# A change to a kernel

A Trainium2 kernel in raw Bass. Each change is traced through the code before it is run; then its result is given, and at the end why.

## The inputs

From the reference program:

~~~python
kernel_name = 'mk_gnn_resnorm_d2_gnn_r16_2f83c0'
~~~

The reference program's inputs, by name, type and shape:

~~~text
x: float32 [2500, 128]
src: int32 [82500]
dst: int32 [82500]
edge_attr_100: float32 [82500, 100]
edge_weight: float32 [82500]
L0_gnn_mlp_w1: float32 [6, 100, 128]
L0_gnn_mlp_b1: float32 [6, 128]
L0_gnn_mlp_w2: float32 [6, 128, 128]
L0_gnn_mlp_b2: float32 [6, 128]
L0_gnn_conv_w1: float32 [6, 128, 128]
L0_gnn_conv_w2: float32 [6, 128, 128]
L0_gnn_conv_b2: float32 [6, 128]
L0_gnn_lin_w: float32 [6, 128, 128]
L0_gnn_lin_b: float32 [6, 128]
L1_gnn_W1: float32 [3, 128, 128]
L1_gnn_b1: float32 [3, 128]
L1_gnn_W2: float32 [3, 128, 128]
L1_gnn_b2: float32 [3, 128]
L1_gnn_eps: float32 [3]
~~~

## The kernel

This version passes the check below. Parts that the changes do not touch are left out, as marked.

~~~python
import concourse.bass as bass
from concourse import mybir
from contextlib import ExitStack
import math
P = 128
N = 2500
E = 82500
F = 128
G = 100
L0 = 6
L1 = 3
TPG = 4
GE = TPG * P
M = 3
U = 168
J = U // M
BLK = 125
BLOCKS = -(-N // BLK)
NP_GROUPS = J
NQ_GROUPS = J * (M - 1)
REAL = -(-E // GE)
# ... lines 22 to 24 left out
assert QT <= NQ_GROUPS * TPG
AS, RS = 4, 7
assert J * (M - 1) % RS == 0 and U % AS == 0 and J % 2 == 0
BG = -(-REAL // L0)
BT = BG * TPG
NG = BG * L0
# ... lines 31 to 34 left out
CLEARS, REC_LOADS, REC_RING = 13, 4, 3
REC_STARTS = [c * RT // REC_LOADS for c in range(REC_LOADS + 1)]
REC_MAX = -(-RT // REC_LOADS)
CLEAR_PARTS = 16
# ... lines 39 to 46 stand in the diff
NP = NCH * CH
START_MAX = N
NCOL = N + WIN
AGG = N + PWIN
NB = NP // P
PAD = 2 * TPG
AHEAD = NCH
LEAD = 4
# ... lines 55 to 61 stand in the diff
RANK_CHUNKS = [(b, min(b + RANK_BLOCKS, BLOCKS)) for b in range(0, BLOCKS, RANK_BLOCKS)]
CUTOFF = 10.0
LN2 = math.log(2.0)
XCLAMP = 40.0
LOG_MAX = 50.0
LN_EPS = 1e-5
EW_W1, EW_W2, EW_N = 0, F, 2 * F
ONES_ROW = 96
G1 = 112
NW_CW2, NW_LIN, NW_NEXT, NW_CB2, NW_LB, NW_N = 0, F, 2 * F, 3 * F, 3 * F + 1, 3 * F + 2
GW_W1, GW_W2, GW_B1, GW_B2, GW_EPS, GW_N = 0, F, 2 * F, 2 * F + 1, 2 * F + 2, 2 * F + 3
# ... lines 73 to 79 stand in the diff
def use_of(u):
    return u // M * (M - 1) + u % M - 1
def group_of(use):
    return use // (M - 1) * M + use % (M - 1) + 1
def added_before(step):
    return sum(not permuted(u) for u in range(step - ADD_LAG))
def gathers_of(g):
    return max(0, min(TPG, QT - g * TPG))
def permuted(u):
    return u % M == 0
def gnn_program(nc, xT_d, srcc_d, dst_d, plan_d, ew_d, attr_d, rec_d, edge_w_d, b2_d, first_w_d, node_w_d, gin_w_d,
# ... lines 91 to 94 left out
    perm_d = nc.dram_tensor("permuted", [PT * P, REC], f32, kind="Internal").ap()
    attrp_d = nc.dram_tensor("attr_permuted", [NP_GROUPS, G1, GE], f32, kind="Internal").ap()
    select_d = nc.dram_tensor("src_select", [NP_GROUPS, P, GE], f32, kind="Internal").ap()
    table_d = [nc.dram_tensor(f"node_table{i}", [NP, F], f32, kind="Internal").ap() for i in range(2)]
    with ExitStack() as ctx:
        def sb(name, shape, dt=f32):
            return ctx.enter_context(nc.sbuf_tensor(name, shape, dt))
        def psum(name, n):
            return [ctx.enter_context(nc.psum_tensor(f"{name}{i}", [P, 512], f32)) for i in range(n)]
        def sem(name):
            return ctx.enter_context(nc.semaphore(name))
# ... lines 106 to 120 left out
        edge_w = sb("edge_w", [P, EW_N])
# ... lines 122 to 124 left out
        node_w = sb("node_w", [P, NW_N])
# ... lines 126 to 136 left out
        shift = sb("shift", [P, 1])
        pshift = sb("pshift", [P, 1])
# ... lines 139 to 141 left out
        span_max = sb("span_max", [P, 1])
        span_i = sb("span_i", [P, 1], i32)
        span_s = sb("span_s", [P, 1], i32)
# ... lines 145 to 151 left out
        ends, ends_all, span = (scratch[:, (4 * TPG + 2 * i) * NG:(4 * TPG + min(2 * i + 2, 5)) * NG] for i in range(3))
# ... lines 153 to 179 left out
        low_hot = sb("low_hot", [P, 2, LOW], bf16)
        pair_hot = sb("pair_hot", [P, 2, NB * WIN], bf16)
        upper, ident_16 = low_hot[:, 0, :], low_hot[:, 1, :]
        dst_hot = sb("dst_hot", [P, 2, TPG, WIN], bf16)
        ones_mat = sb("ones_mat", [P, P], bf16)
# ... lines 185 to 190 left out
        most_edges = sb("most_edges", [P, NCH + 1])
        most_edges_i = sb("most_edges_i", [P, 1], i32)
        buffers = sb("buffers", [P, AS + 2, GE])
        attr = buffers[0:G1, 0:AS]
        select = buffers[:, AS:AS + 2]
# ... lines 196 to 202 left out
        assert spare_at + 2 * RT + BLOCKS + 1 <= 5 * GE + 40
# ... lines 204 to 209 left out
        assert NG + EARLY + PT <= GE and 2 * PT <= GE and RS >= NCH + 2
        win_now = sb("win_now", [P, WIN])
        pwin_now = sb("pwin_now", [P, PWIN])
        xc = sb("xc", [P, 2, GE])
        first_w = xc[:, 1, 0:F]
        ex_msg = sb("ex_msg", [P, 4, GE])
        ex, msg = ex_msg[:, 0:2, :], ex_msg[:, 2:4, :]
        stage_one, step_one = ex[:, 0, :], ex[:, 1, :]
# ... lines 218 to 224 left out
        select_hot = xc[:, :, :].rearrange("p b n -> p (b n)").bitcast(bf16).rearrange("p (b n) -> p b n", b=2)[:, :, 0:GE]
        hot = sb("hot", [P, (M - 1) * TPG, WIN])
        phot = sb("phot", [P, TPG, PWIN])
# ... lines 228 to 240 stand in the diff
        ends_reduced, cosine_done, ready = sem("ends_reduced"), sem("cosine_done"), sem("ready")
        length_set, rec_in, perm_clear = sem("length_set"), slot_sems("rec_in", REC_LOADS), sem("perm_clear")
        buckets_set, rank_sum, rank_used = sem("buckets_set"), sem("rank_sum"), sem("rank_used")
# ... lines 244 to 254 left out
        attr_in, rows_in = slot_sems("attr_in", AS), slot_sems("rows_in", RS)
        select_in, node_rows_in = slot_sems("select_in", 2), sem("node_rows_in")
        src_in = sem("src_in")
        mm1_done, log_done, ssp_done = (slot_sems(s) for s in ("mm1_", "log_", "ssp_"))
        mm2_done, msg_done, agg_done, add_done = (slot_sems(s) for s in
                                                            ("mm2_", "msg_", "agg_", "add_"))
        exp_done = sem("exp_done")
# ... lines 262 to 264 left out
        win_set, count_slices = sem("win_set"), sem("count_slices")
        shift_set = sem("shift_set")
# ... lines 267 to 271 left out
        proj_done, proj_copied = sem("proj_done"), sem("proj_copied")
# ... lines 273 to 276 left out
        x_in, h_kept = sem("x_in"), sem("h_kept")
# ... lines 278 to 303 left out
            def did(self, op):
                op.then_inc(self.sem, 1)
                self.n += 1
            def sync(self):
                self.eng.wait_ge(self.sem, self.n)
        class Uses:
# ... lines 310 to 322 left out
            def wait(self, sems, u):
                self.eng.wait_ge(sems[u % M], self.value(u))
            def wait_part(self, t, u):
                self.eng.wait_ge(part_added[t], self.value(u))
            def wait_step(self, sem, u):
                self.eng.wait_ge(sem, self.reg(U, u + 1))
# ... lines 329 to 332 left out
            def wait_attr(self, u):
                self.eng.wait_ge(attr_in[u % AS], self.reg(U // AS, u // AS + 1, 16))
            def wait_select(self, u):
                self.eng.wait_ge(select_in[u // M % 2], self.reg(J // 2, u // M // 2 + 1, 16))
        def wait_rows(eng, done, u):
# ... lines 338 to 342 left out
            eng.wait_ge(rows_in[use % RS], eng.snap(done * (each - absent[0]) + landed))
# ... lines 344 to 360 left out
        def _(sp):
# ... lines 362 to 373 left out
            sp.dma_start(node_w[:, :], node_w_d[0]).then_inc(node_w_in, 16)
# ... lines 375 to 379 left out
            for c in range(REC_LOADS):
                first, end = REC_STARTS[c], REC_STARTS[c + 1]
                if c >= REC_RING:
                    wait_scattered(sp, c - REC_RING)
                sp.dma_start(rec[:, c % REC_RING, 0:end - first, :], rec_d[:, first:end, :]).then_inc(rec_in[c], 16)
# ... lines 385 to 387 left out
            def store_turned(g):
                sp.wait_ge(perm_kept, g + 1)
                sp.dma_start(attrp_d[g], kept_attr[g % KEEP][0:G1, :]).then_inc(perm_stored[g % KEEP], 16)
# ... lines 391 to 402 left out
            K = load_passes(sp)
            def node_rows(half, rows_stored, rows_used):
                sp.wait_ge(table_in, rows_stored)
                sp.wait_ge(mm2_done[(U - 1) % M], rows_used)
                sp.dma_start(table.rearrange("p (b f) -> p b f", f=F), table_blocks[half]).then_inc(node_rows_in, 16)
            def edge_loads(layer):
                half = sp.snap(layer & 1)
                with sp.Fori(0, K) as k:
                    uses = Uses(sp, layer * K + k).ready(-4, 0, 4)
                    for u in range(U):
# ... lines 413 to 420 left out
                        uses.wait(mm1_done, u - AS)
                        if permuted(u):
                            g = u // M
                            sp.dma_start(attr[:, u % AS, :], attrp_d[g]
                                         ).then_inc(attr_in[u % AS], 16)
                            uses.wait(mm2_done, u - 2 * M)
# ... lines 427 to 429 left out
                        else:
                            g = use_of(u)
                            sp.dma_start(attr[:, u % AS, :], attr_d[g]
                                         ).then_inc(attr_in[u % AS], 16)
            with sp.Fori(0, L0) as layer:
                edge_loads(layer)
                with sp.If(layer < L0 - 1):
                    sp.wait_ge(add_done[(U - 1) % M], (layer + 1) * (K * J) + PRIME)
                    edge_weights(layer + 1)
            sp.wait_ge(add_done[(U - 1) % M], L0 * (K * J) + PRIME)
            sp.dma_start(xT, xT_d).then_inc(x_in, 16)
            sp.wait_ge(node_w_in, 16 * (L0 + 1))
            sp.wait_ge(proj_done, (L0 + 1) * NCH)
# ... lines 443 to 447 left out
        def _(pool):
# ... lines 449 to 451 left out
            pool.memset(ones_mat[:, :], 1.0).then_inc(consts_set, 1)
# ... lines 453 to 486 left out
            K = load_passes(pool)
            def gather(layer, half, pair):
                pool.wait_ge(table_in, layer * (16 * NCH) + 16 * NCH)
                pool.sem_inc(gate, 1)
                with pool.Fori(0, K) as k:
                    uses = Uses(pool, layer * K + k)
                    def gather_uses(first, last):
                        for use in range(first, last):
                            uses.wait(msg_done, group_of(use - RS))
# ... lines 496 to 507 left out
            with pool.If(most > COUNT_MAX):
                each = load_each_passes(pool)
                with pool.Fori(0, L1) as g:
                    pool.wait_ge(table_in, g * (16 * NCH) + (L0 + 2) * (16 * NCH))
# ... lines 512 to 523 left out
        def _(pe):
# ... lines 525 to 528 left out
            def project(d, c, m, copied):
                pe.wait_ge(proj_copied, copied)
# ... lines 531 to 540 left out
            for i in range(2 * len(RANK_CHUNKS)):
                first, end = RANK_CHUNKS[i % len(RANK_CHUNKS)]
                if i >= len(ps_rank):
                    pe.wait_ge(rank_used, i + 1 - len(ps_rank))
# ... lines 545 to 561 left out
            K = load_passes(pe)
            def select_rows(uses, u, layer):
# ... lines 564 to 568 left out
                for t in range(TPG):
                    mm = pe.matmul(ps_g[:, t * F:(t + 1) * F], select[:, u // M % 2, t * P:(t + 1) * P],
                                   table[:, bass.ds(starts[t], F)], start=True, stop=True)
                mm.then_inc(select_done, 1)
            def second_product(uses, u, layer):
                if permuted(u):
                    select_rows(uses, u, layer)
                uses.wait(ssp_done, u)
                uses.wait(seeded, u)
                for t in range(TPG):
                    mm = pe.matmul(ps_w[u % 2][:, t * F:(t + 1) * F], hid[:, u % 2, t * P:(t + 1) * P],
                                   edge_w[:, EW_W2:EW_W2 + F], start=False, stop=(t == TPG - 1), skip_group_check=True)
                mm.then_inc(mm2_done[u % M], 1)
            def aggregate(uses, u):
                uses.wait(msg_done, u)
                if u % M == 1:
                    uses.wait_permuted(hot_done, u)
                uses.wait(add_done, u - 1)
                for t in range(TPG):
                    if permuted(u):
                        mm = pe.matmul(ps_a[:, t * PWIN:(t + 1) * PWIN], msg[:, u % 2, t * F:(t + 1) * F], phot[:, t, :],
                                       start=True, stop=True)
                    else:
                        mm = pe.matmul(ps_a[:, 0:WIN], msg[:, u % 2, t * F:(t + 1) * F], hot[:, (u % M - 1) * TPG + t, :],
                                       start=(t == 0), stop=(t == TPG - 1))
                mm.then_inc(agg_done[u % M], 1)
            def count_tile(uses, q):
                j, t = q // TPG, q % TPG
# ... lines 597 to 607 stand in the diff
                pe.matmul(ps_t[0], node_w[:, NW_CW2:NW_CW2 + F], aggT[:, bass.ds(start, CH)],
# ... lines 609 to 618 stand in the diff
                mm.then_inc(proj_done, 1)
            def prime(layer):
                pe.wait_ge(edge_w_in, layer * 32 + 32)
                pe.wait_ge(b1_set, layer + 1)
                pe.wait_ge(h_kept, layer * NCH + 1)
                for j in range(2):
                    for t in range(TPG):
                        mm = pe.matmul(ps_w[j][:, t * F:(t + 1) * F], ones_row[:, :], b2_row[:, :], start=(t == 0),
                                       stop=(t == TPG - 1), skip_group_check=True)
                mm.then_inc(primed, 1)
            def keep_turning(n):
                for i in range(n):
                    pe.matmul(ps_g[:, 0:GE], ones_mat[:, :], still[:, :].broadcast_to([P, GE]), start=True, stop=True)
            def late_chunks(layer, first):
                pe.wait_ge(picked_done, (layer + 1) * (K * J) + PRIME)
                pe.wait_ge(node_w_in, layer * 16 + 16)
                pe.wait_ge(add_done[(U - 1) % M], (layer + 1) * (K * J) + PRIME)
                for c in range(first, NCH + 2):
                    if c < NCH:
                        if c >= first + 2:
                            pe.wait_ge(n_ssp, layer * NCH + c - 1)
                        pe.matmul(ps_h[c % 2][:, :], node_w[:, NW_CW2:NW_CW2 + F], col(aggT, c),
# ... lines 641 to 644 left out
                    if first <= d < NCH:
# ... lines 646 to 648 left out
                        pe.matmul(ps_w[d % 2][:, :], node_w[:, NW_LIN:NW_LIN + F], hid[:, d % 2, :],
                                  start=True, stop=True).then_inc(n_prod2, 1)
                    d = c - 2
                    if d >= first:
                        pe.wait_ge(h_done, layer * NCH + d + 1)
                        project(d, d, node_w[:, NW_NEXT:NW_NEXT + F], layer * NCH + NCH + d + 1)
            pe.wait_ge(early_set, 1)
            with pe.Fori(0, L0) as layer:
                prime(layer)
                with pe.Fori(0, K) as k:
                    uses = Uses(pe, layer * K + k).ready(-1, -5)
                    for i in range(U):
# ... lines 661 to 671 stand in the diff
                        if i - 3 in EARLY_STEP:
                            with pe.If(early_step > 0):
# ... lines 674 to 681 stand in the diff
                                pe.wait_ge(node_w_in, layer * 16 + 16)
                                uses.wait(add_done, i - 1 - ADD_LAG)
                                uses.wait_count(count_added, counted_until(i) - 1)
                                chunk_prod1(pe.snap(early * CH - CH), layer * NCH + early)
                        if i - 2 in EARLY_STEP:
# ... lines 687 to 696 stand in the diff
                    late_chunks(layer, 0)
            def centre(r, c):
                pe.wait_ge(h_done, (r * L1 + L0) * NCH - (NCH - 1 - c) * r)
                if c >= len(ps_dev):
                    pe.wait_ge(ln_done, r * NCH + c + 1 - len(ps_dev))
                pe.matmul(ps_dev[c % len(ps_dev)], centring, col(hT, c), start=True, stop=False)
                pe.matmul(ps_dev[c % len(ps_dev)], centring, col(xT, c), start=False, stop=True).then_inc(ln_dev, 1)
            def variance(r, c):
                pe.wait_ge(ln_sq, r * NCH + c + 1)
                if r:
                    pe.wait_ge(h_done, (r * L1 + L0) * NCH)
                if c >= 2:
                    pe.wait_ge(ln_done, r * NCH + c - 1)
                pe.matmul(ps_w[c % 2][:, :], mean_mat[:, :], lg[:, c % 2, :], start=True, stop=True).then_inc(ln_var, 1)
            def sum_counts(c):
                if c >= 2:
                    pe.wait_ge(total_seen, c - 1)
                pe.matmul(ps_turn[c % 2][:, 0:nodes_in(c)], ones_mat[:, :], counts[:, NB, c * CH:c * CH + nodes_in(c)],
# ... lines 715 to 729 left out
            pe.wait_ge(proj_copied, (L0 + 1) * NCH + 2)
            layer_norm(0)
            def gin_prod1(g, c):
                pe.wait_ge(z_done, g * NCH + c + 1)
                if c >= 2:
                    pe.wait_ge(n_act, (g + L0) * NCH + c - 1)
                pe.matmul(ps_h[c % 2][:, :], gin_w[:, GW_W1:GW_W1 + F], xc[:, c % 2, :],
                          start=True, stop=True).then_inc(n_prod1, 1)
            def gin_prod2(g, c):
                pe.wait_ge(n_act, (g + L0) * NCH + c + 1)
                if c >= 2:
                    pe.wait_ge(h_done, (g + L0) * NCH + c - 1)
                pe.matmul(ps_w[c % 2][:, :], gin_w[:, GW_W2:GW_W2 + F], hid[:, c % 2, :],
                          start=True, stop=True).then_inc(n_prod2, 1)
            def turn(g, c):
# ... lines 745 to 762 left out
            with pe.If(most > COUNT_MAX):
                each = load_each_passes(pe)
                with pe.Fori(0, L1) as g:
                    for c in range(NCH):
                        pe.wait_ge(ln_done, NCH)
                        pe.wait_ge(h_done, g * NCH + L0 * NCH)
# ... lines 769 to 782 left out
            with pe.Else():
# ... lines 784 to 787 left out
                with pe.Fori(0, L1) as g:
                    early, late = range(0, NB - CH // P), range(NB - CH // P, NB)
                    sums(g, 0, 0, early)
                    pe.wait_ge(h_done, (g + L0) * NCH)
# ... lines 792 to 796 left out
                    for c in range(1, NCH + 1):
# ... lines 798 to 805 left out
                        if c < NCH:
                            sums(g, c, 2, range(NB // 2))
                            pe.wait_ge(h_done, (g + L0) * NCH + c)
# ... lines 809 to 821 left out
        def _(act):
            act.preload_act_table_set("natural_log_exp_and_others")
            act.sem_inc(proj_copied, 2)
            for s in log_done + seeded + [picked_done]:
                act.sem_inc(s, PRIME)
            def store(rows_of_chunk, c, copies, half):
                def to(table):
                    act.wait_ge(proj_copied, copies + 2)
# ... lines 830 to 838 left out
            def project(table, d, c, half):
                act.wait_ge(proj_done, table * NCH + d + 1)
                act.copy(stage[:, c, :], ps_t[d % 2]).then_inc(proj_copied, 1)
# ... lines 842 to 850 left out
            for g in range(NP_GROUPS):
# ... lines 852 to 855 left out
                act.copy(kept_select[g % KEEP], ps_w[g % 2][:, :]).then_inc(perm_kept, 1)
            K = load_passes(act)
            def chunk_softplus(done):
                act.wait_ge(n_clamp, done)
                act.activation(step_one, step_one, ACT.Exp).then_inc(n_exp, 1)
                act.wait_ge(n_exp, done)
                act.activation(step_one, step_one, ACT.Ln, bias=half_col[:, :], scale=0.5).then_inc(n_act, 1)
            def chunk_store(c, done, half):
                act.wait_ge(proj_done, done + NCH)
                act.wait_ge(table_in, (done + (NCH - 1)) * 16)
                act.copy(stage_one, ps_t[0]).then_inc(proj_copied, 1)
                store(stage_one, c, done + NCH, half)
            def keep_picked(uses, v):
                uses.wait_permuted(select_done, v)
                uses.wait(msg_done, v - M)
                act.copy(picked, ps_g[:, :]).then_inc(picked_done, 1)
            def seed(uses, v):
                uses.wait(msg_done, v - 2)
                act.copy(ps_w[v % 2][:, :].rearrange("p (t f) -> p t f", f=F),
                         seed_rows[:, :].unsqueeze(1).broadcast_to([P, TPG, F])).then_inc(seeded[v % M], 1)
            def late_chunks(layer, first, next_half):
                for c in range(first, NCH + 2):
                    if c < NCH:
                        act.wait_ge(n_clamp, layer * NCH + c + 1)
                        act.activation(xc[:, c % 2, :], xc[:, c % 2, :], ACT.Exp).then_inc(n_exp, 1)
                        act.wait_ge(n_exp, layer * NCH + c + 1)
                        act.activation(lg[:, c % 2, :], xc[:, c % 2, :], ACT.Ln, bias=half_col[:, :], scale=0.5
# ... lines 883 to 886 left out
            with act.Fori(0, L0) as layer:
                next_half = act.snap((layer + 1) & 1)
                act.wait_ge(primed, layer + 1)
                act.copy(seed_rows[:, :], ps_w[0][:, 0:F]).then_inc(seed_kept, 1)
                act.wait_ge(seed_kept, layer + 1)
                with act.Fori(0, K) as k:
                    uses = Uses(act, layer * K + k)
                    uses.ready(-1, -5)
                    for u in range(U):
# ... lines 896 to 899 left out
                                chunk_softplus(layer * NCH + load_early(act, EARLY_STEP.index(u - 1), 1))
                        if u - 3 in EARLY_STEP:
                            with act.If(early_step > 0):
# ... lines 903 to 918 stand in the diff
                    late_chunks(layer, 0, next_half)
                act.wait_ge(proj_done, layer * NCH + 2 * NCH)
                act.wait_ge(h_kept, layer * NCH + NCH + 1)
                act.dma_start(node_w[:, :], node_w_d[bass.ds(layer + 1, 1)].rearrange("a p t -> (a p) t")
                              ).then_inc(node_w_in, 16)
            act.wait_ge(table_in, (L0 + 1) * NCH * 16)
            def layer_norm(r):
                for c in range(NCH + 3):
                    if c < NCH:
# ... lines 928 to 930 left out
                        act.activation(lg[:, c % 2, :], ps_dev[c % len(ps_dev)], ACT.Square).then_inc(ln_sq, 1)
                    if 1 <= c <= NCH:
# ... lines 933 to 936 left out
                        act.activation(ex[:, d % 2, :], ps_w[d % 2][:, :], ACT.Ln, bias=eps_col[:, :]
                                       ).then_inc(ln_log, 1)
                        act.wait_ge(ln_log, r * NCH + d + 1)
                        act.activation(ex[:, d % 2, :], ex[:, d % 2, :], ACT.Exp, scale=-0.5).then_inc(ln_inv, 1)
# ... lines 941 to 944 left out
            def gin_relu(g, c):
                act.wait_ge(n_prod1, (g + L0) * NCH + c + 1)
                if c >= 2:
                    act.wait_ge(n_prod2, (g + L0) * NCH + c - 1)
                act.activation(hid[:, c % 2, :], ps_h[c % 2][:, :], ACT.Relu,
                               bias=gin_w[:, GW_B1:GW_B1 + 1]).then_inc(n_act, 1)
            def keep_turned(g, c):
# ... lines 952 to 954 left out
                act.copy(stage[:, c, :], ps_turn[c % 2][:, :]).then_inc(staged, 1)
# ... lines 956 to 966 left out
            with act.Else():
                for c in range(NCH - 1):
                    keep_turned(0, c)
                with act.Fori(0, L1) as g:
                    for c in range(NCH + 1):
                        if c == NCH - 1:
                            act.wait_ge(turned, g * NCH + NCH)
                            act.copy(stage[:, c, :], ps_turn[c % 2][:, :]).then_inc(staged, 1)
# ... lines 975 to 994 left out
            for c in range(NCH):
                act.wait_ge(out_prod, c + 1)
                act.copy(stage[:, c, :], ps_turn[c % 2][:, :]).then_inc(out_copied, 1)
# ... lines 998 to 1005 left out
            act.wait_ge(out_done, 16 * (NCH + (1 if N % P else 0)))
        @block.vector
        def _(dve):
# ... lines 1009 to 1014 left out
            dve.sem_inc(h_kept, 1)
# ... lines 1016 to 1025 left out
            dve.tensor_scalar(ends[:, 0, :], base_f[:, :], -1.0, None, ALU.mult).then_inc(ends_set, 1)
# ... lines 1027 to 1110 left out
            steps.did(dve.tensor_tensor(cut[:, :], cut[:, :], len_raw, ALU.mult))
            steps.sync()
            for c in range(REC_LOADS):
                first, end = REC_STARTS[c], REC_STARTS[c + 1]
                part = rec[:, c % REC_RING, 0:end - first, :]
                dve.wait_ge(rec_in[c], 16)
                steps.did(dve.scalar_tensor_tensor(out=part[:, :, COL_LOCAL], in0=block_f[:, first:end],
                                                   scalar=-float(BLK), in1=src_f[:, first:end], op0=ALU.mult, op1=ALU.add))
                steps.did(dve.tensor_scalar(part[:, :, COL_DST], dst_f[:, QT + first:QT + end], 1.0, None, ALU.add))
                steps.did(dve.tensor_copy(part[:, :, COL_CUT], cut[:, QT + first:QT + end]))
# ... lines 1121 to 1133 left out
            steps.did(dve.tensor_scalar(block_i[:, PAD:PAD + PT], tile_block[32:64, :], float(F), None, ALU.mult))
# ... lines 1135 to 1138 left out
            steps.did(dve.tensor_scalar(src_part, src_all[:, :], LOW.bit_length() - 1, None, ALU.arith_shift_right))
            steps.sync()
            steps.did(dve.tensor_scalar(src_pair[:, :], src_part, float(WIN), 1.0, ALU.mult, ALU.add))
            dve.wait_ge(ends_reduced, 1)
            steps.did(dve.tensor_scalar(base_f[:, :], ends_all[:, 0, :], -1.0, None, ALU.mult))
            steps.did(dve.tensor_tensor(span, ends_all[:, 0, :], ends_all[:, 1, :], ALU.add))
# ... lines 1145 to 1156 stand in the diff
                                               op0=ALU.is_ge, op1=ALU.mult))
            steps.did(dve.tensor_tensor(grouped, grouped, base_f[:, :].unsqueeze(2).broadcast_to([P, NG, TPG]),
                                        ALU.subtract))
            prepare_edge_weights(0)
# ... lines 1161 to 1174 left out
            steps.did(dve.tensor_scalar(pbase_f, dst_read, -1.0, float(FAR), ALU.mult, ALU.add))
            steps.sync()
            dve.scalar_tensor_tensor(out=pends[:, PT:2 * PT], in0=dst_read, scalar=0.0, in1=pbase_f,
                                     op0=ALU.is_gt, op1=ALU.mult).then_inc(pends_set, 1)
            dve.wait_ge(pends_reduced, 1)
            steps.did(dve.tensor_scalar(pbase_f, pends_all[:, PT:2 * PT], -1.0, float(FAR - 1), ALU.mult, ALU.add))
# ... lines 1181 to 1187 left out
            steps.did(dve.tensor_scalar(pspan_i[:, :], pspan_max[:, :], -float(FAR), None, ALU.add))
            steps.did(dve.scalar_tensor_tensor(out=sorted_dst[:, :], in0=pspan_max[:, :], scalar=float(FAR + PWIN),
# ... lines 1190 to 1203 left out
            K = load_passes(dve)
# ... lines 1205 to 1216 left out
            def weigh(uses, u):
                uses.wait_permuted(hot_equal, u)
                dve.tensor_tensor(hot[:, :, :], hot[:, :, :], windows_of(cut, use_of(u % U) * TPG, (M - 1) * TPG)[1],
                                  ALU.mult).then_inc(hot_done, 1)
            def add_window(uses, u):
                if permuted(u):
                    starts = load_starts(mybir.EngineType.DVE, pbase_i, u // M * TPG + PAD, START_MAX)
                    uses.wait(agg_done, u)
                    uses.wait(add_done, u - 1)
                    for t in range(TPG):
                        window = aggT[:, bass.ds(starts[t], PWIN)]
                        if t:
                            uses.wait_part(t - 1, u)
                        dve.tensor_tensor(window, window, ps_a[:, t * PWIN:(t + 1) * PWIN], ALU.add
                                          ).then_inc(part_added[t] if t < TPG - 1 else add_done[u % M], 1)
                else:
                    start = load_start(mybir.EngineType.DVE, base_i, use_of(u) + LEAD, START_MAX)
                    window = aggT[:, bass.ds(start, WIN)]
                    uses.wait(agg_done, u)
                    uses.wait(add_done, u - 1)
                    dve.tensor_tensor(window, window, ps_a[:, 0:WIN], ALU.add).then_inc(add_done[u % M], 1)
            def message(uses, turn, u):
                match(u)
                uses.wait(mm2_done, u)
                if permuted(u):
                    uses.wait_permuted(picked_done, u)
                    gathered = picked
                else:
                    wait_rows(dve, turn, u)
                    gathered = rows[:, use_of(u) % RS, :]
                dve.tensor_tensor(msg[:, u % 2, :], ps_w[u % 2][:, :], gathered, ALU.mult).then_inc(msg_done[u % M], 1)
                if u % M == 1:
# ... lines 1249 to 1257 stand in the diff
                dve.tensor_scalar(pwin_now[:, :], iota[:, 0:PWIN], pshift[:, :], None, ALU.add).then_inc(win_set, 1)
                dve.tensor_scalar(pbase_i[:, PAD:PAD + PT], pbase_kept, pshift[96:128, :], float(START_MAX), ALU.add,
                                  ALU.min).then_inc(win_set, 1)
                dve.tensor_scalar(shift[:, :], shift[:, :], float(WIN), None, ALU.add).then_inc(win_set, 1)
            def window_ready(turn):
                dve.wait_ge(win_set, turn * 6 + 6)
            def count_slices_now(b, n):
# ... lines 1265 to 1271 left out
                dve.tensor_scalar(below, rel_in, float(WIN), None, ALU.is_lt).then_inc(count_slices, 1)
                dve.tensor_tensor(pair_count[:, :], pair_count[:, :], rel_in, ALU.add).then_inc(count_slices, 1)
                dve.wait_ge(count_slices, n * 8 + 6)
                dve.scalar_tensor_tensor(out=inside, in0=rel_in, scalar=0.0, in1=below, op0=ALU.is_ge, op1=ALU.mult
                                         ).then_inc(count_slices, 1)
                dve.wait_ge(count_slices, n * 8 + 7)
                dve.tensor_tensor(pair_count[:, :], pair_count[:, :], inside, ALU.mult).then_inc(count_slices, 1)
                dve.wait_ge(count_slices, n * 8 + 8)
            def count_hot(uses, q):
                before = q - 2
                uses.wait_count(tile_counted[before % TPG], before // TPG)
                if q % TPG == 0:
                    win, dst = windows_of(rel_count, q, TPG)
                    dve.tensor_tensor(dst_hot[:, q // TPG % 2, :, :], win, dst, ALU.is_equal)
                dve.tensor_scalar(low_hot[:, q % 2, :], iota[:, 0:LOW], low_count[:, q:q + 1], None, ALU.is_equal)
                dve.tensor_scalar(pair_hot[:, q % 2, :], iota[:, 1:NB * WIN + 1], pair_count[:, q:q + 1], None,
                                  ALU.is_equal).then_inc(tile_hot[q % TPG], 1)
            def add_counts(uses, j, b):
                start = load_start(mybir.EngineType.DVE, base_i, b * BG + (j + LEAD), START_MAX)
                window = counts[:, :, bass.ds(start, WIN)]
                uses.wait_count(tile_counted[TPG - 1], j)
                uses.wait_count(count_added, j - 1)
                dve.tensor_tensor(window, window, ps_c.rearrange("p (b w) -> p b w", w=WIN), ALU.add
                                  ).then_inc(count_added, 1)
            def chunk_clamp(done):
                dve.wait_ge(n_prod1, done)
                dve.tensor_scalar(step_one, ps_t[0], node_w[:, NW_CB2:NW_CB2 + 1], XCLAMP, ALU.add, ALU.min
                                  ).then_inc(n_clamp, 1)
            def chunk_ssp(done):
                dve.wait_ge(n_act, done)
                dve.scalar_tensor_tensor(out=step_one, in0=ps_t[0], scalar=cb2_ln2[:, :],
                                         in1=step_one, op0=ALU.add, op1=ALU.max).then_inc(n_ssp, 1)
            def chunk_h(start, done):
# ... lines 1305 to 1311 stand in the diff
                with dve.If(layer < L0 - 1):
                    prepare_edge_weights(layer + 1)
            def late_chunks(layer, first):
                for c in range(first, NCH + 2):
                    if c < NCH:
                        dve.wait_ge(n_prod1, layer * NCH + c + 1)
                        dve.tensor_scalar(xc[:, c % 2, :], ps_h[c % 2][:, :], node_w[:, NW_CB2:NW_CB2 + 1],
                                          XCLAMP, ALU.add, ALU.min).then_inc(n_clamp, 1)
                    if first + 1 <= c <= NCH:
                        d = c - 1
                        dve.wait_ge(n_act, layer * NCH + d + 1)
                        dve.scalar_tensor_tensor(out=hid[:, d % 2, :], in0=ps_h[d % 2][:, :], scalar=cb2_ln2[:, :],
                                                 in1=lg[:, d % 2, :], op0=ALU.add, op1=ALU.max).then_inc(n_ssp, 1)
                    if c >= first + 2:
# ... lines 1326 to 1328 left out
                        dve.scalar_tensor_tensor(out=h, in0=ps_w[d % 2][:, :], scalar=node_w[:, NW_LB:NW_LB + 1], in1=h,
                                                 op0=ALU.add, op1=ALU.add).then_inc(h_done, 1)
                dve.sem_inc(h_kept, NCH - first)
            with dve.Fori(0, L0) as layer:
                dve.wait_ge(node_w_in, layer * 16 + 16)
                dve.tensor_scalar(cb2_ln2[:, :], node_w[:, NW_CB2:NW_CB2 + 1], -LN2, None, ALU.add
                                  ).then_inc(cb2_set, 1)
                clear_shift(layer)
# ... lines 1337 to 1343 stand in the diff
                    uses.ready(-1, -5)
                    turn = layer * K + k
                    counted = layer
# ... lines 1347 to 1360 stand in the diff
                                chunk_clamp(layer * NCH + load_early(dve, EARLY_STEP.index(i), 1))
                        if i - 1 in EARLY_STEP:
                            with dve.If(early_step > 0):
# ... lines 1364 to 1371 left out
                        for q in tiles_at(i):
                            count_hot(uses, q)
                        for q in tiles_at(i - 2):
# ... lines 1375 to 1384 stand in the diff
                    late_chunks(layer, 0)
                after_edges(layer)
                with dve.If(layer < L0 - 1):
                    dve.memset(aggT[:, :], 0.0).then_inc(agg_clear, 1)
            def layer_norm(r):
                for d in range(NCH):
                    dve.wait_ge(ln_inv, r * NCH + d + 1)
                    y, v, step = ex[:, d % 2, :], ps_w[d % 2][:, :], xc[:, d % 2, :]
                    for n, (out, in0, scalar, op, other) in enumerate((
                            (step, v, LN_EPS, ALU.add, y),
                            (step, step, -0.5, ALU.mult, y),
# ... lines 1396 to 1398 left out
                        dve.scalar_tensor_tensor(out=out, in0=in0, scalar=scalar, in1=other, op0=op, op1=ALU.mult
                                                 ).then_inc(ln_newton, 1)
                    dve.wait_ge(ln_newton, (r * NCH + d) * 3 + 3)
                    dve.tensor_tensor(col(hT, d), ps_dev[d % len(ps_dev)], step, ALU.mult).then_inc(ln_done, 1)
            dve.tensor_tensor(centring, ident, mean_mat[:, :], ALU.subtract).then_inc(centring_set, 1)
            for c in range(NCH):
                dve.wait_ge(total_summed, c + 1)
                dve.tensor_reduce(most_edges[:, c:c + 1], ps_turn[c % 2][:, 0:nodes_in(c)], AX.X, ALU.max
                                  ).then_inc(total_seen, 1)
# ... lines 1408 to 1414 stand in the diff
                dve.wait_ge(gin_w_in, g * 16 + 16)
                dve.tensor_scalar(eps1[:, :], gin_w[:, GW_EPS:GW_EPS + 1], 1.0, None, ALU.add).then_inc(eps1_set, 1)
            def gin_z(g, c):
                dve.wait_ge(eps1_set, g + 1)
                dve.wait_ge(agg_in, g * NCH + c + 3)
                if c >= 2:
                    dve.wait_ge(n_prod1, (g + L0) * NCH + c - 1)
                dve.scalar_tensor_tensor(out=xc[:, c % 2, :], in0=col(hT, c), scalar=eps1[:, :],
                                         in1=col(aggT, c), op0=ALU.mult, op1=ALU.add).then_inc(z_done, 1)
            def gin_h(g, c):
                dve.wait_ge(n_prod2, (g + L0) * NCH + c + 1)
                dve.tensor_scalar(col(hT, c), ps_w[c % 2][:, :], gin_w[:, GW_B2:GW_B2 + 1], None, ALU.add
                                  ).then_inc(h_done, 1)
            most = load_most_edges(dve)
            with dve.If(most > COUNT_MAX):
                each = load_each_passes(dve)
                with dve.Fori(0, L1) as g:
                    set_eps1(g)
                    dve.memset(aggT[:, :], 0.0).then_inc(agg_clear, 1)
                    clear_shift(g + L0)
# ... lines 1435 to 1441 stand in the diff
                            start = dve.value_load(base_i[0:1, bass.ds((t >> 2) + LEAD, 1)], min_val=0, max_val=START_MAX)
                            window_ready(L0 * K + g * each + k)
                            dve.wait_ge(each_add, n + 1)
# ... lines 1445 to 1448 left out
                            window = aggT[:, bass.ds(start, WIN)]
                            dve.wait_ge(each_agg, n + 1)
                            dve.tensor_tensor(window, window, ps_a[:, 0:WIN], ALU.add).then_inc(each_add, 1)
# ... lines 1452 to 1456 left out
                    dve.wait_ge(h_done, (g + L0 + 1) * NCH)
                    dve.sem_inc(gin_w_free, 1)
            with dve.Else():
                with dve.Fori(0, L1) as g:
# ... lines 1461 to 1473 left out
                    dve.wait_ge(h_done, (g + L0 + 1) * NCH)
                    dve.sem_inc(gin_w_free, 1)
            layer_norm(1)
def kernel(x, src, dst, edge_attr_100, edge_weight, L0_gnn_mlp_w1, L0_gnn_mlp_b1, L0_gnn_mlp_w2, L0_gnn_mlp_b2,
# ... lines 1478 to 1492 left out
    attr = padded(arr(edge_attr_100), REAL * GE)
    attr = np.concatenate([attr[:, :ONES_ROW], np.ones((REAL * GE, 1), np.float32), attr[:, ONES_ROW:],
                           np.zeros((REAL * GE, G1 - G - 1), np.float32)], axis=1)
    rec = np.ascontiguousarray(attr[QT * P:(QT + RT) * P, :REC].reshape(RT, P, REC).transpose(1, 0, 2))
    attr = np.ascontiguousarray(attr[:NQ_GROUPS * GE].reshape(NQ_GROUPS, GE, G1).transpose(0, 2, 1))
# ... lines 1498 to 1505 left out
    edge_w = np.concatenate([w1, arr(L0_gnn_mlp_w2)], axis=2)
    first_w = np.ascontiguousarray(arr(L0_gnn_conv_w1)[0])
    next_w = np.roll(arr(L0_gnn_conv_w1), -1, axis=0)
    edge_w = np.concatenate([edge_w, edge_w[:1]])
    b2_row = np.ascontiguousarray(arr(L0_gnn_mlp_b2)[:, None, :])
    b2_row = np.concatenate([b2_row, b2_row[:1]])
    node_w = np.concatenate([arr(L0_gnn_conv_w2), arr(L0_gnn_lin_w), next_w, arr(L0_gnn_conv_b2)[:, :, None],
                             arr(L0_gnn_lin_b)[:, :, None]], axis=2)
    node_w = np.concatenate([node_w, node_w[:1]])
# ... lines 1515 to 1529 left out
~~~

## The check

Each version is built for the chip and then run in the instruction-level simulator with its race detector on. The run must end, and the outputs must be finite and agree with the reference within bounds. A version can fail by a data race, a semaphore race, a deadlock, NaN or inf, wrong values, a read of memory that it has not written, or a refusal by the build. The simulator fills memory that was never written with NaN and refuses most reads of bytes that still belong to an earlier tile.

## Change 1, to the kernel above

~~~diff
--- before.py
+++ after.py
@@ -39,8 +39,10 @@
 KEEP = 4
 READ = 5
 COL_LOCAL, COL_DST, COL_CUT = 101, 102, 103
-WIN, PWIN = 32, 128
+WIN, PWIN, ONES = 24, 128, 32
 KMAX = N // WIN + 1
+WIN_MUL, WIN_SHIFT = 2731, 16
+assert all(span * WIN_MUL >> WIN_SHIFT == span // WIN for span in range(N + 1))
 FILL_CHUNK, FILL_FIRST = 4, 14
 CH = 512
 NCH = -(-N // CH)
@@ -55,7 +57,7 @@
 PRIME = 4
 EARLY_STEP = [72, 120, 159]
 EARLY = len(EARLY_STEP)
-ADD_LAG = 6
+ADD_LAG = 7
 COUNT_MAX = 255
 LOW = P
 RANK_BLOCKS = 2
@@ -73,7 +75,7 @@
 def count_steps():
     bounds, steps = [1] + EARLY_STEP, []
     for first, end in zip(bounds, EARLY_STEP):
-        steps += [first + 3 + 5 * j + t for j in range((end - first - 5) // 5) for t in range(TPG)]
+        steps += [first + 3 + 4 * j + t for j in range((end - first - 5) // 4) for t in (0, 0, 1, 2)]
     return steps[:BT]
 COUNT_STEP = count_steps()
 assert len(COUNT_STEP) == BT
@@ -228,13 +230,13 @@
         in_window = phot[:, :, :].rearrange("p t w -> p (t w)")[:, 0:3 * BT].rearrange("p (j q) -> p j q", j=3)
         lo = ex_msg[:, :, :].rearrange("p b n -> p (b n)").bitcast(bf16)[:, 0:NP]
         hi, mid, lo = parts = [hi_mid[:, 0, :], hi_mid[:, 1, :], lo]
-        ps_h, ps_w, (ps_a, ps_g) = (psum(name, 2) for name in ("ps_h", "ps_w", "ps_a"))
+        ps_h, ps_w, (ps_a, ps_g) = (psum(name, n) for name, n in (("ps_h", 3), ("ps_w", 2), ("ps_a", 2)))
         ps_turn = [ps_a, ps_g]
-        ps_rank = ps_h + ps_w + ps_turn
-        ps_pair = ctx.enter_context(nc.psum_tensor("ps_pair", [P, 1024], f32))
-        ps_t = [ps_pair[:, 0:512], ps_pair[:, 512:1024]]
+        ps_rank = ps_h[0:2] + ps_w + ps_turn
+        ps_pair = ctx.enter_context(nc.psum_tensor("ps_pair", [P, 512], f32))
+        ps_t = [ps_pair[:, :], ps_h[2][:, :]]
         ps_c = ps_pair[:, 0:(NB + 1) * WIN]
-        ps_dev = [t[:, :] for t in ps_h] + ps_t
+        ps_dev = [t[:, :] for t in ps_h[0:2]] + ps_t
         dst_in, first_in, plan_in, consts_in, consts_set = (sem(s) for s in
             ("dst_in", "first_in", "plan_in", "consts_in", "consts_set"))
         pre, ends_set, bases_set = sem("pre"), sem("ends_set"), sem("bases_set")
@@ -597,11 +599,9 @@
                 uses.wait_count(tile_hot[t], j)
                 if t == 0:
                     uses.wait_count(count_added, j - 1)
-                for first in range(0, NB * WIN, 512):
-                    end = min(first + 512, NB * WIN)
-                    pe.matmul(ps_c[:, first:end], low_hot[:, q % 2, :], pair_hot[:, q % 2, first:end],
-                              start=(t == 0), stop=(t == TPG - 1), skip_group_check=True)
-                pe.matmul(ps_c[t * WIN:(t + 1) * WIN, NB * WIN:(NB + 1) * WIN], ones_mat[:, 0:WIN], dst_hot[:, j % 2, t, :],
+                pe.matmul(ps_c[:, 0:NB * WIN], low_hot[:, q % 2, :], pair_hot[:, q % 2, :],
+                          start=(t == 0), stop=(t == TPG - 1), skip_group_check=True)
+                pe.matmul(ps_c[t * ONES:(t + 1) * ONES, NB * WIN:(NB + 1) * WIN], ones_mat[:, 0:ONES], dst_hot[:, j % 2, t, :],
                           start=False, stop=(t == TPG - 1), skip_group_check=True).then_inc(tile_counted[t], 1)
             def chunk_prod1(start, done):
                 pe.wait_ge(proj_copied, done + (NCH + 1))
@@ -609,10 +609,11 @@
                           start=True, stop=True).then_inc(n_prod1, 1)
             def chunk_prod2(done):
                 pe.wait_ge(n_ssp, done)
-                pe.matmul(ps_t[1], node_w[:, NW_LIN:NW_LIN + F], step_one, start=True, stop=True
+                pe.matmul(ps_t[0], node_w[:, NW_LIN:NW_LIN + F], step_one, start=True, stop=True
                           ).then_inc(n_prod2, 1)
             def chunk_project(done):
                 pe.wait_ge(h_done, done)
+                pe.wait_ge(h_kept, done + 1)
                 for j in range(CH // P):
                     mm = pe.matmul(ps_t[0][:, j * P:(j + 1) * P], step_one[:, j * P:(j + 1) * P],
                                    node_w[:, NW_NEXT:NW_NEXT + F], start=True, stop=True)
@@ -661,11 +662,13 @@
                         if i in EARLY_STEP:
                             early_step = load_early(pe, EARLY_STEP.index(i))
                         uses.wait_attr(i)
-                        uses.wait(ssp_done, i - 2)
-                        pe.matmul(ps_h[i % 2][:, :], edge_w[0:G1, EW_W1:EW_W1 + F], attr[:, i % AS, :],
+                        if i == 2:
+                            pe.wait_ge(proj_copied, layer * NCH + (NCH + 2))
+                        uses.wait(ssp_done, i - 3)
+                        pe.matmul(ps_h[i % 3][:, :], edge_w[0:G1, EW_W1:EW_W1 + F], attr[:, i % AS, :],
                                   start=True, stop=True).then_inc(mm1_done[i % M], 1)
-                        if i >= 2:
-                            second_product(uses, i - 2, layer)
+                        if i >= 3:
+                            second_product(uses, i - 3, layer)
                         elif i == 1:
                             with pe.If(k < 1):
                                 keep_turning(FILL_FIRST)
@@ -674,8 +677,8 @@
                                 chunk_project(layer * NCH + load_early(pe, EARLY_STEP.index(i - 3), 1))
                         for q in tiles_at(i - 1):
                             count_tile(uses, q)
-                        if i >= 4:
-                            aggregate(uses, i - 4)
+                        if i >= 5:
+                            aggregate(uses, i - 5)
                         if i in EARLY_STEP:
                             with pe.If(early_step > 0):
                                 early = load_early(pe, EARLY_STEP.index(i), 1)
@@ -687,10 +690,10 @@
                             with pe.If(early_step > 0):
                                 chunk_prod2(layer * NCH + load_early(pe, EARLY_STEP.index(i - 2), 1))
                     uses = Uses(pe, layer * K + k)
-                    for i in range(U, U + 4):
-                        if i - 2 < U:
-                            second_product(uses, i - 2, layer)
-                        aggregate(uses, i - 4)
+                    for i in range(U, U + 5):
+                        if i - 3 < U:
+                            second_product(uses, i - 3, layer)
+                        aggregate(uses, i - 5)
                 with pe.If(load_early(pe, EARLY - 1) > 0):
                     late_chunks(layer, EARLY)
                 with pe.Else():
@@ -903,16 +906,20 @@
                                 early = load_early(act, EARLY_STEP.index(u - 3), 1)
                                 chunk_store(act.snap(early - 1), layer * NCH + early, next_half)
                         uses.wait(mm1_done, u)
-                        act.activation(xc[:, u % 2, :], ps_h[u % 2][:, :], ACT.Exp).then_inc(exp_done, 1)
+                        act.activation(xc[:, u % 2, :], ps_h[u % 3][:, :], ACT.Exp).then_inc(exp_done, 1)
                         uses.wait_step(exp_done, u)
                         act.activation(xc[:, u % 2, :], xc[:, u % 2, :], ACT.Ln, bias=half_col[:, :]
                                        ).then_inc(log_done[u % M], 1)
-                        if u >= 2 and permuted(u - 2):
-                            keep_picked(uses, u - 2)
-                        if u >= 1:
-                            seed(uses, u - 1)
+                        if u >= 3 and permuted(u - 3):
+                            keep_picked(uses, u - 3)
+                        if u >= 2:
+                            seed(uses, u - 2)
                     uses = Uses(act, layer * K + k)
-                    seed(uses, U - 1)
+                    for u in range(U, U + 3):
+                        if permuted(u - 3):
+                            keep_picked(uses, u - 3)
+                        if u - 2 < U:
+                            seed(uses, u - 2)
                 with act.If(load_early(act, EARLY - 1) > 0):
                     late_chunks(layer, EARLY, next_half)
                 with act.Else():
@@ -1145,12 +1152,12 @@
             steps.sync()
             steps.did(dve.tensor_reduce(span_max[:, :], span, AX.X, ALU.max))
             steps.sync()
-            steps.did(dve.tensor_copy(span_i[:, :], span_max[:, :]))
+            steps.did(dve.tensor_scalar(span_i[:, :], span_max[:, :], float(WIN_MUL), None, ALU.mult))
             dve.wait_ge(plan_in, 16)
             steps.did(dve.tensor_tensor(plan[:, 0:NG], base_f[:, :], plan[:, 0:NG], ALU.subtract))
             steps.did(dve.tensor_scalar(sorted_dst[:, :], span_max[:, :], float(WIN), None, ALU.is_lt))
             steps.sync()
-            steps.did(dve.tensor_scalar(span_s[:, :], span_i[:, :], WIN.bit_length() - 1, None, ALU.arith_shift_right))
+            steps.did(dve.tensor_scalar(span_s[:, :], span_i[:, :], WIN_SHIFT, None, ALU.arith_shift_right))
             steps.did(dve.tensor_reduce(slack[:, :], plan[:, 0:NG], AX.X, ALU.min))
             steps.sync()
             steps.did(dve.scalar_tensor_tensor(out=sorted_dst[:, :], in0=slack[:, :], scalar=0.0, in1=sorted_dst[:, :],
@@ -1249,9 +1256,10 @@
                     weigh(uses, u)
             def clear_shift(layer):
                 dve.memset(shift[:, :], 0.0).then_inc(shift_set, 1)
+                dve.memset(pshift[:, :], -float(PWIN)).then_inc(shift_set, 1)
             def window_starts(turn):
                 dve.tensor_scalar(win_now[:, :], iota[:, 0:WIN], shift[:, :], None, ALU.add).then_inc(win_set, 1)
-                dve.tensor_scalar(pshift[:, :], shift[:, :], float(PWIN // WIN), None, ALU.mult).then_inc(win_set, 1)
+                dve.tensor_scalar(pshift[:, :], pshift[:, :], float(PWIN), None, ALU.add).then_inc(win_set, 1)
                 dve.tensor_scalar(base_i[:, LEAD:LEAD + NG], base_f[64:96, :], shift[64:96, :], float(START_MAX), ALU.add, ALU.min
                                   ).then_inc(win_set, 1)
                 dve.wait_ge(win_set, turn * 6 + 3)
@@ -1305,7 +1313,7 @@
                 dve.wait_ge(n_prod2, done)
                 dve.wait_ge(h_kept, done)
                 for out, signal in ((step_one, h_done), (hT[:, bass.ds(start, CH)], h_kept)):
-                    dve.scalar_tensor_tensor(out=out, in0=ps_t[1], scalar=node_w[:, NW_LB:NW_LB + 1],
+                    dve.scalar_tensor_tensor(out=out, in0=ps_t[0], scalar=node_w[:, NW_LB:NW_LB + 1],
                                              in1=hT[:, bass.ds(start, CH)], op0=ALU.add, op1=ALU.add
                                              ).then_inc(signal, 1)
             def after_edges(layer):
@@ -1337,7 +1345,7 @@
                 with dve.Fori(0, K) as k:
                     dve.wait_ge(cb2_set, layer + 1)
                     dve.wait_ge(agg_clear, layer + 1)
-                    dve.wait_ge(shift_set, layer + 1)
+                    dve.wait_ge(shift_set, layer * 2 + 2)
                     window_starts(layer * K + k)
                     n = dve.snap(layer * K + k)
                     uses = Uses(dve, n)
@@ -1347,14 +1355,14 @@
                     for i in range(U):
                         if i in EARLY_STEP:
                             early_step = load_early(dve, EARLY_STEP.index(i))
-                        if i >= 5:
-                            add_window(uses, i - 5)
-                        if i >= 3:
-                            message(uses, turn, i - 3)
+                        if i >= 6:
+                            add_window(uses, i - 6)
+                        if i >= 4:
+                            message(uses, turn, i - 4)
                         uses.wait(log_done, i)
                         uses.wait(mm2_done, i - 2)
                         dve.scalar_tensor_tensor(out=hid[:, i % 2, :], in0=xc[:, i % 2, :], scalar=LOG_MAX,
-                                                 in1=ps_h[i % 2][:, :], op0=ALU.min, op1=ALU.max
+                                                 in1=ps_h[i % 3][:, :], op0=ALU.min, op1=ALU.max
                                                  ).then_inc(ssp_done[i % M], 1)
                         if i in EARLY_STEP:
                             with dve.If(early_step > 0):
@@ -1375,10 +1383,10 @@
                             if q % TPG == TPG - 1:
                                 add_counts(uses, q // TPG, counted)
                     uses = Uses(dve, layer * K + k)
-                    for i in range(U, U + 5):
-                        add_window(uses, i - 5)
-                        if i - 3 < U:
-                            message(uses, turn, i - 3)
+                    for i in range(U, U + 6):
+                        add_window(uses, i - 6)
+                        if i - 4 < U:
+                            message(uses, turn, i - 4)
                 with dve.If(load_early(dve, EARLY - 1) > 0):
                     late_chunks(layer, EARLY)
                 with dve.Else():
@@ -1408,7 +1416,7 @@
             dve.wait_ge(total_seen, NCH)
             steps.did(dve.tensor_reduce(most_edges[:, NCH:NCH + 1], most_edges[:, 0:NCH], AX.X, ALU.max))
             steps.sync()
-            dve.tensor_scalar(most_edges_i[:, :], most_edges[:, NCH:NCH + 1], 1.0 / WIN, float(COUNT_MAX + 1), ALU.mult,
+            dve.tensor_scalar(most_edges_i[:, :], most_edges[:, NCH:NCH + 1], 1.0 / ONES, float(COUNT_MAX + 1), ALU.mult,
                               ALU.min).then_inc(counts_ready, 1)
             layer_norm(0)
             def set_eps1(g):
@@ -1435,7 +1443,7 @@
                     with dve.Fori(0, each) as k:
                         dve.wait_ge(eps1_set, g + 1)
                         dve.wait_ge(agg_clear, g + (L0 + 1))
-                        dve.wait_ge(shift_set, g + (L0 + 1))
+                        dve.wait_ge(shift_set, g * 2 + (L0 + 1) * 2)
                         window_starts(L0 * K + g * each + k)
                         with dve.Fori(0, EACH) as t:
                             n = dve.snap(g * (each * EACH) + k * EACH + t)
~~~

### Trace

1. Hunks in order.
 - Constants: WIN 32→24, ONES=32, WIN_MUL/WIN_SHIFT replace a shift; ADD_LAG 6→7; `count_steps` uses a stride of 4 with two tiles on one step.
 - PSUM: ps_h has three banks, ps_pair one, ps_t[1] is ps_h[2], ps_c is ps_pair.
 - PE: `count_tile` uses one matmul plus a 32-row ones matmul; `chunk_prod2` targets ps_t[0]; `chunk_project` also waits h_kept; mm1 uses ps_h[i % 3] and waits ssp_done(i-3); second product moves to i-3 and aggregate to i-5; the tail grows.
 - ACT: exp reads ps_h[u % 3]; keep_picked at u-3, seed at u-2, tail of three.
 - DVE: span divided by multiplication; pshift accumulates; shift_set counts by two; chunk_h reads ps_t[0]; add_window at i-6, message at i-4; final scale 1/ONES.

2. PSUM space and shapes. The banks are 3 + 2 + 2 + 1 = 8, all that exist. NCH=5, NP=2560, NB=20, so NB*WIN=480 and ps_c is 504 columns, inside one 512-column bank. The ones matmul writes partitions t*32 to t*32+31, a legal column tile.

3. Accumulation bits in ps_c. The t=0 matmul has start=True over 128 partitions and clears the bank in all four quadrants. Each quadrant then gets one start=False ones matmul on columns 480:504, where the bits are clear, so it overwrites. The Trainium skill states that rule for the PSUM bits. The 128-partition total then carries a factor of 32, which `1.0 / ONES` removes.

4. Division. 24*2731 = 65544, an excess of 8 per 24. For span 24q+23 the remainder is 62813+8q, below 65536 until q=340; q is at most 104. The largest product, 2500*2731 = 6,827,500, is below 2^24, so fp32 holds it exactly.

5. Window shifts. `clear_shift` now makes two increments, and waits read layer*2+2 and g*2+(L0+1)*2, matching clear number g+L0+1. pshift starts at -128 and becomes 0 at the first `window_starts`, then 128. win_set still gets six increments a turn. The replaced factor 128//24 would have been 5, so this rewrite was needed.

6. Counting. REAL=162, BG=27, BT=108. Groups per segment are 16, 10 and 8, that is 136 tiles, cut to 108. The last group before 72 runs at 64, 64, 65, 66 and is added at DVE step 68. Does the double tile overwrite low_hot? `before = q - 2` makes tile 4j+1 wait for 4j-1, counted at PE step s-1, which needs only DVE step s-2. No cycle, and each slot is free.

7. ps_t[0] under the early chunk. prod1 is read by clamp and ssp; prod2 waits n_ssp; both chunk_h reads precede h_done and h_kept, and `pe.wait_ge(h_kept, done + 1)` covers the second. The initial h_kept of 1 makes done+1 exact. Count tiles resume at DVE 75 / PE 76; tile_hot there follows ssp(75), hence log_done(75), which is behind the ACT copy in chunk_store. Ordered.

8. ps_h[2] against projections. `pe.wait_ge(proj_copied, layer * NCH + (NCH + 2))` at i == 2 equals the initial 2 plus NCH per table, so every earlier copy from ps_t[1] has finished. Late chunks wait for the final add_done, past ssp(167). Closed.

9. Deadlock question: DVE ssp(i) waits mm2_done(i-2), now issued at PE step i+1. That PE step needs ssp_done(i-2) and seeded(i-2). ACT makes that seed at step i, after log(i), once msg_done(i-4) comes from the head of DVE step i, before ssp(i). PE's aggregate(i-5) at step i needs add_done(i-6), also at that head. The loop advances. In the early chain, chunk_h cannot be later than DVE e+2, since ssp(e+3) waits a log behind chunk_store on ACT; mm2(e), which ssp(e+2) needs, stands ahead of chunk_project on PE.

10. ADD_LAG: prod1 at e waits add_done(e-8), produced at DVE step e-2, and `added_before` covers range(e-7). They agree.

11. xc has two slots: exp(u) writes `xc[:, u % 2, :]`, and DVE ssp(u-2) reads the same slot. What keeps exp(u) behind ssp(u-2)? Formerly PE ran `uses.wait(ssp_done, i - 2)` before mm1(i), and ACT ran `uses.wait(mm1_done, u)`, so the order came through mm1. The new wait is ssp_done(i-3), because ps_h has three banks while xc still has two.

12. Middle trip, u=80. ACT step 79 ends with seed(77), which waits msg_done(75). DVE issues message(75) at step 79, after ssp(78) on its strict FIFO queue. So exp(80) follows ssp(78); the steady state is closed by the seed wait.

13. First trips. Seeds start with `if u >= 2`.
 - u=2: ACT steps 0 and 1 have no seed. mm1(2) waits ssp_done(-1), an earlier pass, and proj_copied. exp(2) writes xc[0], which ssp(0) reads. No order.
 - u=3: step 2 ran seed(0), waiting msg_done(-2). mm1(3) waits ssp_done(0). exp(3) writes xc[1], which ssp(1) reads. No order.
 - u=4: step 3 ran keep_picked(0), waiting select_done(0) and msg_done(-3), then seed(1), waiting msg_done(-1). mm1(4) waits ssp_done(1). exp(4) writes xc[0], which ssp(2) reads. ssp(2) may itself start only after mm2(0) of PE step 3, so the two can be close in time.
 - u=5: seed(2) at step 4 waits msg_done(0), behind ssp(3). Closed again.

14. Could left-out lines 896 to 899 hold a wait on ssp_done? They lie between `for u in range(U):` and the deeply indented `chunk_softplus`. The load of early_step for ACT and the two conditions around chunk_softplus, by the DVE pattern, take just four lines. No printed wait orders these reads: exp_done is ACT's own, attr_in follows mm1_done(u-4), and the first count tile is at step 4, read by PE at step 5.

15. Tails. ACT runs keep_picked(165), seed(166), seed(167); PE runs second products 165 to 167 and aggregates 163 to 167; DVE adds 162 to 167. All uses are covered once.

16. Weighing. Space, arithmetic, counting and the pipeline's waits hold. The removed implied wait leaves xc unprotected at u = 2, 3 and 4 of every pass, a write by ACT against a read by DVE with nothing between them. The expectation is a data race report; the residual doubt is the four unprinted lines.

Verdict before the run: it fails with a data race (chance of passing: 14 in 100).

### Result

The version failed with a data race.

~~~text
RaceCondition: Single-core race (core 0)
WRITE(xc) without proper synchronization with prior op READ(xc) which is DVE instruction #462, but this WRITE is only synchronized with DVE instructions through #452.
Prior Instruction I-15648 : DVE TensorScalarPtr wait:S[mm2_1]>=R[DVE_tmp_15645] out=[dt.float32@hid_set:[[1536, 128], [1, 512]]] in=[dt.float32@xc_set:[[1024, 128], [1, 512]], 50, dt.float32@ps_h0_set:[[512, 128], [1, 512]]] op0=AluOpType.min reverse0=False op1=AluOpType.max reverse1=False apply_transpose=False is_tensor_scalar_addr=False is_scalar_tensor_tensor=True is_tensor_tensor_scan=False negate_second_output=False  update:S[ssp_0]++1
Current Instruction I-12522 : ACT Activation wait:S[mm1_2]>=R[Activation_tmp_12505] out=[dt.float32@xc_set:[[1024, 128], [1, 512]]] in=[dt.float32@ps_h2_set:[[512, 128], [1, 512]], 0, 1, 0] func=ActivationFunctionType.Exp  update:S[exp_done]++1
~~~

## Trying a fix

Step 13 found this at u=2. The prior READ(xc), DVE #462, waits `mm2_1`, uses `ps_h0` and increments `ssp_0`: ssp(0). The ACT WRITE waits `mm1_2` and reads `ps_h2`: exp(2), ordered only through DVE #452. It needs `ssp_done` for u - 2, likewise at 3 and 4.

~~~diff
--- before.py
+++ after.py
@@ -907,4 +907,5 @@
                                 chunk_store(act.snap(early - 1), layer * NCH + early, next_half)
                         uses.wait(mm1_done, u)
+                        uses.wait(ssp_done, u - 2)
                         act.activation(xc[:, u % 2, :], ps_h[u % 3][:, :], ACT.Exp).then_inc(exp_done, 1)
                         uses.wait_step(exp_done, u)
~~~

Each exp(u) now follows the last DVE read of its `xc` slot, while `ps_h` keeps three banks and mm1 its lead. From u=5 the seed already implied this order; for u=2 to 4, ssp(u-2) needs only earlier ACT steps, so no cycle appears. The counts come from the same `Uses` method that serves msg_done at -2. The risk left is a second fault that this race hid, in the denser counting or in the early chunks. Chance of passing: 77 in 100.

The patched version passed the check.

The run confirms that the added wait closes the race and that no deadlock appears in the simulator; the patched version was not run on a chip. The patch cures the fault and keeps three `ps_h` banks. It gives up only the unsafe overlap of exp(u) with ssp(u-2) at u = 2, 3 and 4; elsewhere in a pass the order already held. Putting PE's `uses.wait(ssp_done, i - 2)` back would also order it, at the cost of the mm1 lead.

## Why change 1 failed

A slot may be overwritten only after its last reader has finished, and a wait on another engine's signal carries that order only if that signal is ordered after the read. Before the change, PE's `uses.wait(ssp_done, i - 2)` before mm1(i) carried it to ACT. The Trainium skill's overview says that engines run independently and that unsynchronised access to the same memory is a real hazard, so a chip could overwrite the value before DVE reads it (not run).

The trace in hindsight. The verdict before the run was right. Step 11 decided it by asking what keeps exp(u) behind ssp(u-2) once PE waits only for ssp_done(i-3). Step 12 showed the seed wait covering the middle trips, and step 13 found the first ones open. Step 14 guessed at the content of the left-out ACT lines; the message settles that they do not order this pair, while for u = 3 and 4 the finding rests on the printed lines alone. The pass of the patched version, which adds only this wait, raises no objection to the accumulation bits, division, counting, `ps_t[0]` sharing and tails closed in steps 3 to 10 and 15.

To carry over. When one buffer of a pipeline gains a slot and a wait is relaxed to match, list every other buffer that the old wait also protected through a chain of engines. Check the first trips separately, where a wait that covers the steady state may not have begun.
